# A change to a kernel

A Trainium2 kernel in Tile for eight cores. Each change is traced through the code before it is run; then its result is given, and at the end why.

## The inputs

From the reference program:

~~~python
kernel_name = 'mk_macaron_d1_jaxref_r8_867f2d'
_drawn_inputs = setup_float32
def setup_float32(seed: int=0):
    np.random.seed(seed)
    _w = jnp.asarray
    def _L0_attn_setup():
        import jax, jax.numpy as jnp
        import numpy as np
        B, L, D = (2, 256, 128)
        H, HD = (16, 64)
        LD = 32
        key = jax.random.key(0)
        ks = jax.random.split(key, 6)
        s = lambda fan_in: 1.0 / np.sqrt(fan_in)
        x_bld = jax.random.normal(ks[0], (B, L, D), dtype=jnp.float32)
        Wq = jax.random.normal(ks[1], (D, H, HD), dtype=jnp.float32) * s(D)
        Wkv_down = jax.random.normal(ks[2], (D, LD), dtype=jnp.float32) * s(D)
        Wk_up = jax.random.normal(ks[3], (LD, H, HD), dtype=jnp.float32) * s(LD)
        Wv_up = jax.random.normal(ks[4], (LD, H, HD), dtype=jnp.float32) * s(LD)
        Wout = jax.random.normal(ks[5], (H, HD, D), dtype=jnp.float32) * s(H * HD)
        return {'x_bld': x_bld, 'Wq': Wq, 'Wkv_down': Wkv_down, 'Wk_up': Wk_up, 'Wv_up': Wv_up, 'Wout': Wout}
    _L0_attn_in = _L0_attn_setup()
    def _L0_ffn_setup():
        import jax, jax.numpy as jnp
        import numpy as np
        INT4_QMAX = 7.0
        def simulate_quantize_int4(w):
            scale = jnp.max(jnp.abs(w)) / INT4_QMAX
            q = jnp.clip(jnp.round(w / scale), -8.0, 7.0)
            return q * scale
        key = jax.random.key(0)
        k_x, k_w, k_bias, k_a, k_b = jax.random.split(key, 5)
        d_in, features, rank = (128, 128, 16)
        x = jax.random.normal(k_x, (4, 1024, d_in), dtype=jnp.float32)
        kernel = jax.random.normal(k_w, (d_in, features), dtype=jnp.float32)
        bias = jax.random.normal(k_bias, (features,), dtype=jnp.float32)
        a = jax.random.normal(k_a, (d_in, rank), dtype=jnp.float32) * (1.0 / np.sqrt(d_in))
        b = jax.random.normal(k_b, (rank, features), dtype=jnp.float32) * 0.01
        return {'x': x, 'kernel': kernel, 'bias': bias, 'a': a, 'b': b}
    _L0_ffn_in = _L0_ffn_setup()
    _d = {'L0_attn_x_bld': _L0_attn_in['x_bld'], 'L0_attn_Wq': _L0_attn_in['Wq'], 'L0_attn_Wkv_down': _L0_attn_in['Wkv_down'], 'L0_attn_Wk_up': _L0_attn_in['Wk_up'], 'L0_attn_Wv_up': _L0_attn_in['Wv_up'], 'L0_attn_Wout': _L0_attn_in['Wout'], 'L0_ffn_kernel': _L0_ffn_in['kernel'], 'L0_ffn_bias': _L0_ffn_in['bias'], 'L0_ffn_a': _L0_ffn_in['a'], 'L0_ffn_b': _L0_ffn_in['b']}
    _x0 = _d['L0_attn_x_bld']
    _d['L0_attn_x_bld'] = jax.random.normal(jax.random.fold_in(jax.random.key(0), 1), (16, 512, 128), dtype=_x0.dtype)
    del _x0
    return _d
def setup_float32(seed=0):
    import zlib
    import numpy as np
    out = dict(_drawn_inputs(seed))
    spreads = {}
    factors = {'L0_ffn_a': 8.0, 'L0_ffn_b': 8.0}
    for name, (base, spread) in spreads.items():
        noise = np.random.default_rng([zlib.crc32(name.encode()), seed]).standard_normal(out[name].shape)
        drawn = base * np.exp(spread * noise) if base else spread * noise
        out[name] = jnp.asarray(drawn.astype(out[name].dtype))
    for name, factor in factors.items():
        out[name] = (out[name] * factor).astype(out[name].dtype)
    return out
def setup_inputs():
    return {k: jnp.asarray(v).astype(jnp.bfloat16) for k, v in setup_float32(0).items()}
~~~

## The kernel

This version passes the check below.

~~~python
import concourse.bass as bass
from concourse import mybir
from concourse.libnrt import PhysicalAddress, get_dma_mask_from_physical, logical_to_physical_core_id
BF = mybir.dt.bfloat16
F32 = mybir.dt.float32
ALU = mybir.AluOpType
ACTF = mybir.ActivationFunctionType
AX = mybir.AxisListType
NT = 8
MAGIC = 12582912.0
R7 = 0.14285714924335479736328125
def input_shard_spec():
    return {"L0_attn_x_bld": (("core_a", "core_b", "hbm"), None, None)}
def kernel(tc, ins, outs):
    nc = tc.nc
    out = outs[0]
    x = ins["L0_attn_x_bld"]
    Wq, Wkv = ins["L0_attn_Wq"], ins["L0_attn_Wkv_down"]
    Wk, Wv, Wo = ins["L0_attn_Wk_up"], ins["L0_attn_Wv_up"], ins["L0_attn_Wout"]
    kern, bias, la, lb = ins["L0_ffn_kernel"], ins["L0_ffn_bias"], ins["L0_ffn_a"], ins["L0_ffn_b"]
    V, S, G, PE = nc.vector, nc.scalar, nc.gpsimd, nc.tensor
    with tc.sbuf_pool(name="cst", bufs=1) as cst, \
         tc.sbuf_pool(name="wk", bufs=5) as wk, \
         tc.sbuf_pool(name="pp", bufs=6) as pp, \
         tc.sbuf_pool(name="fb", bufs=2) as fb, \
         tc.psum_pool(name="ps", bufs=2) as ps, \
         tc.psum_pool(name="py", bufs=2) as py, \
         tc.psum_pool(name="pm", bufs=2) as pm:
        def m_tile(shape, dt, name):
            return pm.tile(shape, dt, name=name, tag="m")
        x_sb = cst.tile([128, NT, 128], BF, name="x_sb")
        xv = x.rearrange("b (t p) d -> p (b t) d", p=128)
        kern_sb = cst.tile([128, 128], BF, name="kern_sb")
        wq_sb = cst.tile([128, 8, 128], BF, name="wq_sb")
        wk_sb = cst.tile([32, 8, 128], BF, name="wk_sb")
        a_sb = cst.tile([128, 16], BF, name="a_sb")
        b_sb = cst.tile([16, 128], BF, name="b_sb")
        wkv_sb = cst.tile([128, 32], BF, name="wkv_sb")
        bias_bc = cst.tile([128, 128], BF, name="bias_bc")
        wv_sb = cst.tile([32, 8, 128], BF, name="wv_sb")
        wo_sb = cst.tile([128, 8, 128], BF, name="wo_sb")
        nc.sync.dma_start(out=kern_sb[:], in_=kern[:, :])
        S.dma_start(out=x_sb[:, 0:4, :], in_=xv[:, 0:4, :])
        nc.sync.dma_start(out=a_sb[:], in_=la[:, :])
        S.dma_start(out=wk_sb[:], in_=Wk.rearrange("c (p two) k -> c p (two k)", two=2))
        S.preload_act_table_set("natural_log_exp_and_others")
        nc.sync.dma_start(out=b_sb[:], in_=lb[:, :])
        nc.sync.dma_start(out=wq_sb[:], in_=Wq.rearrange("d (p two) k -> d p (two k)", two=2))
        nc.sync.dma_start(out=wkv_sb[:], in_=Wkv[:, :])
        nc.sync.dma_start(out=bias_bc[:], in_=bias.rearrange("(o f) -> o f", o=1).to_broadcast((128, 128)))
        nc.sync.dma_start(out=x_sb[:, 4:8, :], in_=xv[:, 4:8, :])
        nc.sync.dma_start(out=wv_sb[:], in_=Wv.rearrange("c (p two) k -> c p (two k)", two=2))
        nc.sync.dma_start(out=wo_sb[:], in_=Wo.rearrange("(p two) k o -> (two k) p o", two=2))
        ones = cst.tile([128, 128], BF, name="ones")
        ident = cst.tile([128, 128], BF, name="ident")
        cen = cst.tile([128, 128], BF, name="cen")
        wkT = cst.tile([128, 8, 2, 32], BF, name="wkT")
        wkvZ = cst.tile([128, 640], BF, name="wkvZ")
        eps = cst.tile([128, 1], F32, name="eps")
        mhalf = cst.tile([128, 4], F32, name="mhalf")
        v1 = cst.tile([128, NT, 33], BF, name="v1")
        wvT = cst.tile([128, 8, 128], BF, name="wvT")
        recv = cst.tile([128, 8, NT, 128], BF, name="recv")
        warm = cst.tile([128, 512], BF, name="warm")
        recvx = cst.tile([128, 8, NT, 128], BF, name="recvx")
        recvf = cst.tile([1, 8, 1], F32, name="recvf")
        V.memset(warm[:], 0.0)
        V.memset(ones[:], 1.0)
        G.memset(cen[:], -1.0 / 128)
        G.affine_select(out=ident[:], in_=ones[:], pattern=[[-1, 128]], base=0, channel_multiplier=1,
                        compare_op=ALU.is_equal, fill=0.0)
        G.affine_select(out=cen[:], in_=cen[:], pattern=[[-1, 128]], base=0, channel_multiplier=1,
                        compare_op=ALU.not_equal, fill=127.0 / 128)
        V.memset(wkT[:], 0.0)
        V.memset(wkvZ[:], 0.0)
        V.memset(eps[:], 1e-5)
        V.memset(v1[:], 1.0)
        V.memset(mhalf[:], -0.5)
        G.memset(wvT[:], 0.0)
        G.memset(recvf[:], 0.0)
        x1 = cst.tile([128, NT, 128], BF, name="x1")
        xpb = cst.tile([128, NT, 128], F32, name="xpb")
        x1nT = cst.tile([128, NT, 128], BF, name="x1nT")
        xT = cst.tile([128, NT, 128], BF, name="xT")
        latZ = cst.tile([128, NT, 4, 128], BF, name="latZ")
        lat4 = cst.tile([128, NT, 128], BF, name="lat4")
        wkv4 = cst.tile([128, 4, 32], BF, name="wkv4")
        V.memset(latZ[:, 2:4, :, :], 0.0)
        G.memset(latZ[:, 4:8, :, :], 0.0)
        qT = cst.tile([128, 2, 4, 512], BF, name="qT")
        r_all = cst.tile([128, NT, 16], F32, name="r_all")
        weff = cst.tile([128, 128], BF, name="weff")
        wc = cst.tile([128, 128], BF, name="wc")
        hb = cst.tile([128, 128], BF, name="hb")
        wqk = cst.tile([128, 4, 128], BF, name="wqk")
        wvo = cst.tile([128, 4, 128], BF, name="wvo")
        yn_all = cst.tile([128, NT, 4, 4, 32], BF, name="yn_all")
        def small(n):
            return cst.tile([128, 1], F32, name=n)
        def warm_up(n, cols=512):
            pz = py.tile([128, 512], F32, name="pz", tag="y")
            for _ in range(n):
                PE.matmul(pz[:, 0:cols], warm[:, 0:128], warm[:, 0:cols], start=True, stop=True)
        def stats(src, n, mv):
            st = wk.tile([128, 4, 6], F32, name="st")
            for i in range(n):
                V.bn_stats(out=st[:, i, :], in_=src[:, i, :])
            for i in range(n):
                V.bn_aggr(out=mv[:, i, :], in_=st[:, i, :])
        def rstd(mv, n, on_act):
            ve = wk.tile([128, 4], F32, name="ve")
            rs = wk.tile([128, 4], F32, name="rs")
            if on_act:
                S.activation(ve[:, 0:n], mv[:, 0:n, 1], ACTF.Ln, bias=eps[:])
                S.activation(rs[:, 0:n], ve[:, 0:n], ACTF.Exp, scale=-0.5)
            else:
                G.tensor_scalar(out=ve[:, 0:n], in0=mv[:, 0:n, 1], scalar1=1e-5, scalar2=None, op0=ALU.add)
                G.tensor_tensor(out=rs[:, 0:n], in0=ve[:, 0:n], in1=mhalf[:, 0:n], op=ALU.pow)
            return rs
        def new_mv():
            return wk.tile([128, 4, 2], F32, name="mv")
        def norm(src, mv, rs, i, dst):
            V.tensor_scalar(out=dst, in0=src, scalar1=mv[:, i, 0:1], scalar2=rs[:, i:i + 1],
                            op0=ALU.subtract, op1=ALU.mult)
        def ffn_psum(t, w, xt):
            pf = m_tile([128, 128], F32, "pf")
            PE.matmul(pf[:], xt, w[:], start=True, stop=True)
            return pf
        def put_x1(t, pf, rs):
            V.scalar_tensor_tensor(out=x1[:, t, :], in0=pf[:], scalar=rs, in1=xpb[:, t, :], op0=ALU.mult, op1=ALU.add)
        def q_half(t, h):
            pq = m_tile([128, 2, 128], F32, "pq")
            for i in range(2):
                PE.matmul(pq[:, i, :], wqk[:, 2 * h + i, :], x1nT[:, t, :], start=True, stop=True, skip_group_check=True)
            return pq
        def lat_half(t, h, pool=None):
            pl = m_tile([128, 2, 128], F32, "pl") if pool is None else pool.tile([128, 2, 128], F32, name="pl", tag="y")
            for i in range(2):
                j = 2 * h + i
                PE.matmul(pl[:, i, :], wkvZ[:, j * 128:j * 128 + 128], x1nT[:, t, :], start=True, stop=True,
                          skip_group_check=True)
            return pl
        def v_proj(t):
            pvv = m_tile([128, 32], F32, "pvv")
            PE.matmul(pvv[:], x1nT[:, t, :], wkv_sb[:], start=True, stop=True)
            V.tensor_copy(v1[:, t, 0:32], pvv[:])
        def q_cols(t):
            return qT[:, t // 4, :, (t % 4) * 128:(t % 4) * 128 + 128]
        def bias_add(t0, n):
            G.tensor_tensor(out=xpb[:, t0:t0 + n, :], in0=x_sb[:, t0:t0 + n, :],
                            in1=hb[:].unsqueeze(1).to_broadcast((128, n, 128)), op=ALU.add)
        def front1(t0):
            yield
            ts = slice(t0, t0 + 2)
            c0 = (t0 - 4) * 128
            pf = m_tile([128, 2, 128], F32, "pf2")
            for i in range(2):
                PE.matmul(pf[:, i, :], xT[:, t0 + i, :], wc[:], start=(i == 0), stop=(i == 1), skip_group_check=True)
            for i in range(2):
                put_x1(t0 + i, pf[:, i, :], state["rs4"][:, t0 - 4 + i:t0 - 3 + i])
            if t0 == 6:
                send(5, recvx[:], x1[:])
            yield
            mv = new_mv()
            stats(x1[:, ts, :], 2, mv)
            yield
            rs = rstd(mv, 2, False)
            yield
            xn = wk.tile([128, 2, 128], BF, name="xn4")
            for i in range(2):
                norm(x1[:, t0 + i, :], mv, rs, i, xn[:, i, :])
            yield
            pt2 = m_tile([128, 2, 128], BF, "pt2")
            for i in range(2):
                PE.transpose(pt2[:, i, :], xn[:, i, :], ident[:])
            V.tensor_copy(x1nT[:, ts, :], pt2[:])
            yield
            xf = x1nT[:, ts, :].rearrange("p t c -> p (t c)")
            pl = m_tile([128, 320], F32, "pl4")
            PE.matmul(pl[:, 0:256], wkv4[:].rearrange("p r c -> p (r c)"), xf, start=True, stop=False, skip_group_check=True)
            for i in range(2):
                PE.matmul(pl[:, 256 + 32 * i:288 + 32 * i], x1nT[:, t0 + i, :], wkv_sb[:], start=False, stop=(i == 1),
                          skip_group_check=True)
            V.tensor_copy(lat4[:, ts, :], pl[:, 0:256].rearrange("p (t c) -> p t c", t=2))
            V.tensor_copy(v1[:, ts, 0:32], pl[:, 256:320].rearrange("p (t c) -> p t c", t=2))
            for j in range(4):
                nc.sync.dma_start(out=latZ[32 * j:32 * j + 32, ts, j, :], in_=lat4[32 * j:32 * j + 32, ts, :])
            for g in range(4):
                yield
                pq = m_tile([128, 256], F32, "pq4")
                PE.matmul(pq[:], wqk[:, g, :], xf, start=True, stop=True)
                V.tensor_copy(qT[:, 1, g, c0:c0 + 256], pq[:])
        def y_half(t, h):
            pt = m_tile([128, 2, 128], BF, "pty")
            for g in range(2):
                PE.transpose(pt[:, g, :], yn_all[:, t, 2 * h + g, :, :].rearrange("p a c -> p (a c)"), ident[:])
            return pt
        def first_half(t):
            state["ynT7"] = ynT = cst.tile([128, 1, 4, 128], BF, name="ynT7")
            yield
            V.tensor_copy(ynT[:, 0, 0:2, :], y_half(t, 0)[:])
        def last_tail(t):
            ynT = state["ynT7"]
            yield
            po = m_tile([128, 128], F32, "pox")
            for g in range(2):
                PE.matmul(po[:], ynT[:, 0, g, :], wvo[:, g, :], start=(g == 0), stop=False)
            pt = y_half(t, 1)
            check_ok()
            V.tensor_copy(ynT[:, 0, 2:4, :], pt[:])
            check_send()
            for g in range(2, 4):
                PE.matmul(po[:], ynT[:, 0, g, :], wvo[:, g, :], start=(g == 0), stop=(g == 3))
            x2 = wk.tile([128, 1, 128], BF, name="x2")
            V.tensor_tensor(out=x2[:, 0, :], in0=po[:], in1=x1[:, t, :], op=ALU.add)
            mv = new_mv()
            stats(x2, 1, mv)
            x2b = wk.tile([128, 2, 128], F32, name="x2b")
            G.tensor_tensor(out=x2b[:, 0, :], in0=x2[:, 0, :], in1=hb[:], op=ALU.add)
            pt3 = m_tile([128, 128], BF, "pt3")
            PE.transpose(pt3[:], x2[:, 0, :], ident[:])
            xT3 = wk.tile([128, 2, 128], BF, name="xT3")
            S.copy(xT3[:, 0, :], pt3[:])
            std = wk.tile([128, 1], F32, name="std")
            S.activation(std[:], mv[:, 0, 1:2], ACTF.Sqrt, bias=eps[:])
            rs = wk.tile([128, 4], F32, name="rs")
            V.reciprocal(rs[:, 0:1], std[:])
            pf = m_tile([128, 128], F32, "pf3")
            PE.matmul(pf[:], xT3[:, 0, :], wc[:], start=True, stop=True)
            V.scalar_tensor_tensor(out=recv[:, 0, t, :], in0=pf[:], scalar=rs[:, 0:1], in1=x2b[:, 0, :],
                                   op0=ALU.mult, op1=ALU.add)
        def arms():
            for arm in tc.SwitchCoreId([mybir.EngineType.Pool, mybir.EngineType.SP], n=128):
                rank = arm.logical % 8
                yield arm, rank, [logical_to_physical_core_id(arm.logical - rank + r, trn_type="TRN2") for r in range(8)]
        def send(i, dst, src):
            for arm, rank, phys in arms():
                if rank:
                    pa = PhysicalAddress.from_phys(phys[0])
                    cc.remote_dma(dst[:, rank], src, remote_sem=cc.sems[i], pid=pa.pnc, routing_id=pa.rid,
                                  dma_engine_mask=get_dma_mask_from_physical(phys[rank], phys[0]))
                elif i == 5:
                    cc.wait_entry_barrier(synchronizes=[dst])
                elif i == 6:
                    G.tensor_copy(dst[:, 0], src)
        def take(i, phys, dst):
            total = sum(bin(get_dma_mask_from_physical(phys[r], phys[0])).count("1") for r in range(1, 8))
            cc.wait_inc(cc.sems[i], total, acquire=[dst[:, 1:8]])
        def store(i, ts):
            for arm, rank, phys in arms():
                if rank == 0:
                    take(i, phys, recv[:, :, ts[0]:ts[-1] + 1, :])
                    for t in ts:
                        nc.sync.dma_start(out=ov[:, :, t, :], in_=recv[:, :, t, :])
        def check_ok():
            ok = cst.tile([128, NT, 16], F32, name="ok")
            okb = cst.tile([128, 128], BF, name="okb")
            state["okb"] = okb
            V.tensor_scalar(out=ok[:], in0=r_all[:], scalar1=1e-20, scalar2=1e20, op0=ALU.max, op1=ALU.min)
            V.tensor_tensor(out=okb[:], in0=ok[:].rearrange("p t h -> p (t h)"),
                            in1=r_all[:].rearrange("p t h -> p (t h)"), op=ALU.is_equal)
        def check_send():
            pn = py.tile([1, 128], F32, name="pn", tag="y")
            PE.matmul(pn[:], ones[:, 0:1], state["okb"][:], start=True, stop=True)
            low = cst.tile([1, 1], F32, name="low")
            V.tensor_reduce(out=low[:], in_=pn[:], axis=AX.X, op=ALU.min)
            flag = cst.tile([1, 1], F32, name="flag")
            V.tensor_scalar(out=flag[:], in0=low[:], scalar1=127.5, scalar2=None, op0=ALU.is_lt)
            send(6, recvf[:], flag[:])
        def tail(ts):
            n, t0 = len(ts), ts[0]
            ynT = wk.tile([128, 2, 4, 128], BF, name="ynT")
            for k, t in enumerate(ts):
                yield
                pt = m_tile([128, 4, 128], BF, "pty")
                for g in range(4):
                    PE.transpose(pt[:, g, :], yn_all[:, t, g, :, :].rearrange("p a c -> p (a c)"), ident[:])
                V.tensor_copy(ynT[:, k, :, :], pt[:])
            for k, t in enumerate(ts):
                yield
                if k == 0:
                    po = m_tile([128, 2, 128], F32, "pox")
                for g in range(4):
                    PE.matmul(po[:, k, :], ynT[:, k, g, :], wvo[:, g, :], start=(g == 0), stop=(g == 3),
                              skip_group_check=True)
            x2 = wk.tile([128, 2, 128], BF, name="x2")
            V.tensor_tensor(out=x2[:, 0:n, :], in0=po[:, 0:n, :], in1=x1[:, t0:t0 + n, :], op=ALU.add)
            mv = new_mv()
            stats(x2, n, mv)
            x2b = wk.tile([128, 2, 128], F32, name="x2b")
            hbb = hb[:].unsqueeze(1).to_broadcast((128, n, 128))
            if n == 2:
                rs = rstd(mv, n, False)
            if t0 != 2:
                G.tensor_tensor(out=x2b[:, 0:n, :], in0=x2[:, 0:n, :], in1=hbb, op=ALU.add)
            yield
            if t0 == 2:
                G.tensor_tensor(out=x2b[:, 0:n, :], in0=x2[:, 0:n, :], in1=hbb, op=ALU.add)
            pt3 = m_tile([128, 2, 128], BF, "pt3")
            for k in range(n):
                PE.transpose(pt3[:, k, :], x2[:, k, :], ident[:])
            xT3 = wk.tile([128, 2, 128], BF, name="xT3")
            V.tensor_copy(xT3[:, 0:n, :], pt3[:, 0:n, :])
            yield
            if n == 1:
                rs = rstd(mv, n, True)
            pf = m_tile([128, 2, 128], F32, "pf3")
            for k in range(n):
                PE.matmul(pf[:, k, :], xT3[:, k, :], wc[:], start=True, stop=True, skip_group_check=True)
            for k, t in enumerate(ts):
                V.scalar_tensor_tensor(out=recv[:, 0, t, :], in0=pf[:, k, :], scalar=rs[:, k:k + 1], in1=x2b[:, k, :],
                                       op0=ALU.mult, op1=ALU.add)
            send(t0 // 2, recv[:, :, t0:t0 + n, :], recv[:, 0, t0:t0 + n, :])
            if t0 == 6:
                return
            yield
            store(t0 // 2, ts)
        chunks = []
        for t in range(NT):
            for jp in range(2):
                kbs = list(range(t % 4))
                kbs.insert(1 if t == NT - 1 and jp == 1 else len(kbs), t % 4)
                for i, kb in enumerate(kbs):
                    chunks.append((t // 4, t % 4, jp, kb, i == 0, i == len(kbs) - 1))
        state = {}
        def emit_S(c, before_exp=None, after_mm=None):
            b, qt, jp, kb, first, last = c
            s = ps.tile([128, 4, 2, 128], F32, name="s")
            for j in range(4):
                PE.matmul(s[:, j, :, :], latZ[:, b * 4 + kb, j, :],
                          qT[:, b, jp * 2:jp * 2 + 2, qt * 128:qt * 128 + 128], start=True, stop=True,
                          skip_group_check=True)
            if after_mm:
                after_mm()
            if before_exp:
                before_exp()
            p = pp.tile([128, 4, 2, 128], BF, name="p")
            S.activation(p[:], s[:], ACTF.Exp, scale=0.125)
            if kb == qt:
                G.affine_select(out=p[:], in_=p[:], pattern=[[0, 8], [1, 128]], base=0, channel_multiplier=-1,
                                compare_op=ALU.is_ge, fill=0.0)
            return p
        def emit_AV(c, p):
            b, qt, jp, kb, first, last = c
            t = b * 4 + qt
            if first:
                state["y", t, jp] = py.tile([128, 2, 4, 33], F32, name="y")
            y, yn = state["y", t, jp], yn_all[:, t, :, :, :]
            for g in range(2):
                for j in range(4):
                    PE.matmul(y[:, g, j, :], p[:, j, g, :], v1[:, b * 4 + kb, :],
                              start=first and g == 0 and j == 0, stop=last and g == 1 and j == 3,
                              skip_group_check=True)
            if last:
                rr = r_all[:, t, jp * 8:jp * 8 + 8].rearrange("p (g j) -> p g j", g=2)
                V.reciprocal(rr, y[:, :, :, 32])
                V.tensor_tensor(out=yn[:, jp * 2:jp * 2 + 2, :, :], in0=y[:, :, :, 0:32],
                                in1=rr.unsqueeze(3).to_broadcast((128, 2, 4, 32)), op=ALU.mult)
                if jp == 0 and t == 7:
                    add("t7a", first_half(t))
                if jp == 1:
                    if t in (1, 3, 5):
                        add("t%d" % t, tail((t - 1, t)))
                    elif t >= 6:
                        add("t%d" % t, tail((t,)) if t == 6 else last_tail(t))
        early = {4: "f2"}
        table = {
            3: "f2 f2", 4: "f2 f3", 6: "f3", 7: "f3", 8: "f3 f4", 9: "f4", 10: "f3 f4", 11: "f3 w", 12: "f4 f6", 13: "f4 f6",
            14: "f6 t1", 15: "f4 f4", 16: "f4 t1 f6", 17: "f4 f4", 18: "f6", 19: "w", 20: "f6", 21: "f6 w",
            22: "f6", 23: "f6", 24: "f6", 25: "t1", 26: "t1", 27: "t3", 28: "t3", 29: "t3", 30: "t1 t3", 31: "t5",
            32: "t1", 33: "t5 t3", 34: "t5 t3", 35: "t5", 36: "t6 t1", 37: "t5 t6", 38: "t5 t6", 39: "t3", 40: "t7a", 41: "t5 t6", 42: "t7",
        }
        tasks = {}
        def run(name):
            if next(tasks[name], False) is False:
                del tasks[name]
        def add(name, gen):
            tasks[name] = gen
            next(gen)
        ov = out.rearrange("(r b) (t p) d -> p r (b t) d", r=8, p=128)
        with tc.collective(replica_groups=[list(range(8))], shared_outs=[recv[:], recvx[:], recvf[:]], sems=7) as cc:
          with tc.manual_schedule(engines={mybir.EngineType.PE, mybir.EngineType.Activation, mybir.EngineType.DVE,
                                           mybir.EngineType.SP, mybir.EngineType.Pool}):
            amax = cst.tile([128, 1], BF, name="amax")
            warm_up(4)
            warm_up(1, 256)
            V.tensor_reduce(out=amax[:], in_=kern_sb[:], axis=AX.X, op=ALU.max, apply_absolute_value=True)
            pa = m_tile([1, 128], BF, "pa")
            PE.transpose(pa[:], amax[:], ident[:])
            gmax = cst.tile([1, 1], BF, name="gmax")
            V.tensor_reduce(out=gmax[:], in_=pa[:], axis=AX.X, op=ALU.max)
            warm_up(1)
            pg = m_tile([128, 1], F32, "pg")
            PE.matmul(pg[:], ones[0:1, :], gmax[:], start=True, stop=True)
            pat = m_tile([16, 128], BF, "pat")
            PE.transpose(pat[:], a_sb[:], ident[:])
            aT = cst.tile([16, 128], BF, name="aT")
            S.mul(aT[:], pat[:], 0.5)
            pk = ps.tile([128, 8, 32], BF, name="pk", tag="s")
            for i in range(8):
                PE.transpose(pk[:, i, :], wk_sb[:, i, :], ident[0:32, 0:32])
            S.copy(wkT[0:64, :, 0, :], pk[0:64, :, :])
            S.copy(wkT[64:128, :, 1, :], pk[64:128, :, :])
            ptx = m_tile([128, 3, 128], BF, "ptx3")
            for i in range(1, 4):
                PE.transpose(ptx[:, i - 1, :], x_sb[:, i, :], ident[:])
            warm_up(2, 256)
            rg, gm, s0, e0, e1, scale = small("rg"), small("gm"), small("s0"), small("e0"), small("e1"), small("scale")
            rinv, d0, d1, nd, hs = small("rinv"), small("d0"), small("d1"), small("nd"), small("hs")
            q0 = cst.tile([128, 128], F32, name="q0")
            q1 = cst.tile([128, 128], F32, name="q1")
            V.tensor_copy(gm[:], pg[:])
            V.reciprocal(rg[:], pg[:])
            V.tensor_scalar(out=s0[:], in0=gm[:], scalar1=R7, scalar2=None, op0=ALU.mult)
            V.tensor_scalar(out=rinv[:], in0=rg[:], scalar1=7.0, scalar2=None, op0=ALU.mult)
            V.scalar_tensor_tensor(out=e0[:], in0=s0[:], scalar=-8.0, in1=gm[:], op0=ALU.mult, op1=ALU.add)
            V.tensor_scalar(out=q0[:], in0=kern_sb[:], scalar1=rinv[:], scalar2=384.0, op0=ALU.mult, op1=ALU.add)
            V.tensor_tensor(out=e1[:], in0=e0[:], in1=s0[:], op=ALU.add)
            mv0 = new_mv()
            stats(x_sb[:, 0:1, :], 1, mv0)
            rs0 = rstd(mv0, 1, True)
            S.mul(hb[:], bias_bc[:], 0.5)
            xn0 = cst.tile([128, 128], BF, name="xn0")
            G.tensor_scalar(out=xn0[:], in0=x_sb[:, 0, :], scalar1=mv0[:, 0, 0:1], scalar2=rs0[:, 0:1],
                            op0=ALU.subtract, op1=ALU.mult)
            bias_add(0, 1)
            bias_add(1, 3)
            S.copy(xT[:, 1:4, :], ptx[:])
            wqT = cst.tile([128, 8, 128], BF, name="wqT")
            for half in range(2):
                pt = ps.tile([128, 4, 128], BF, name="ptq", tag="s")
                for i in range(4):
                    PE.transpose(pt[:, i, :], wq_sb[:, half * 4 + i, :], ident[:])
                S.copy(wqT[:, half * 4:half * 4 + 4, :], pt[:])
            V.scalar_tensor_tensor(out=scale[:], in0=e1[:], scalar=R7, in1=s0[:], op0=ALU.mult, op1=ALU.add)
            V.tensor_scalar(out=q0[:], in0=q0[:], scalar1=-384.0, scalar2=None, op0=ALU.add)
            V.scalar_tensor_tensor(out=d0[:], in0=scale[:], scalar=-8.0, in1=gm[:], op0=ALU.mult, op1=ALU.add)
            V.tensor_scalar(out=hs[:], in0=scale[:], scalar1=0.5, scalar2=None, op0=ALU.mult)
            V.tensor_tensor(out=d1[:], in0=d0[:], in1=scale[:], op=ALU.add)
            V.tensor_tensor(out=nd[:], in0=d1[:], in1=rg[:], op=ALU.mult)
            V.scalar_tensor_tensor(out=q1[:], in0=q0[:], scalar=nd[:], in1=q0[:], op0=ALU.mult, op1=ALU.add)
            warm_up(1, 256)
            pt0 = m_tile([128, 128], BF, "pt0")
            PE.transpose(pt0[:], xn0[:], ident[:])
            S.copy(xT[:, 0, :], pt0[:])
            pab = m_tile([128, 128], F32, "pab")
            PE.matmul(pab[:], aT[:], b_sb[:], start=True, stop=True)
            V.tensor_scalar(out=q1[:], in0=q1[:], scalar1=MAGIC, scalar2=-MAGIC, op0=ALU.add, op1=ALU.add)
            V.tensor_scalar(out=q1[:], in0=q1[:], scalar1=-8.0, scalar2=7.0, op0=ALU.max, op1=ALU.min)
            pw = ps.tile([128, 8, 64], F32, name="pw", tag="s")
            for i in range(8):
                PE.matmul(pw[:, i, :], wqT[:, i, :], wkT[:, i, :, :], start=(i == 0), stop=(i == 7), skip_group_check=True)
            S.copy(wqk[:], pw[:].rearrange("p (g i) c -> p g (i c)", g=4))
            V.scalar_tensor_tensor(out=weff[:], in0=q1[:], scalar=hs[:], in1=pab[:], op0=ALU.mult, op1=ALU.add)
            warm_up(2, 128)
            pf0 = ffn_psum(0, weff, xT[:, 0, :])
            pc = m_tile([128, 128], F32, "pc")
            PE.matmul(pc[:], cen[:], weff[:], start=True, stop=True)
            warm_up(3, 256)
            S.copy(wc[:], pc[:])
            def wv_heads(par):
                pv = m_tile([128, 4, 32], BF, "pv")
                for k in range(4):
                    PE.transpose(pv[:, k, :], wv_sb[:, 2 * k + par, :], ident[0:32, 0:32])
                return pv
            def wv_copy(copy, pv, par):
                for hh in range(2):
                    copy(wvT[hh * 64:hh * 64 + 64, par::2, par * 64 + hh * 32:par * 64 + hh * 32 + 32],
                         pv[hh * 64:hh * 64 + 64, :, :])
            pv0 = wv_heads(0)
            mv1, mva, mvb, mv2, mvc = (cst.tile([128, 4, 2], F32, name="mvh%d" % i) for i in range(5))
            st1, st2, stc = (cst.tile([128, 4, 6], F32, name="sth%d" % i) for i in range(3))
            mv4 = cst.tile([128, 4, 2], F32, name="mv4")
            st4 = cst.tile([128, 4, 6], F32, name="st4")
            xn2 = cst.tile([128, 4, 128], BF, name="xn2")
            V.bn_stats(out=st1[:, 0, :], in_=x_sb[:, 1, :])
            V.bn_stats(out=st1[:, 1, :], in_=x_sb[:, 2, :])
            V.tensor_tensor(out=x1[:, 0, :], in0=pf0[:], in1=xpb[:, 0, :], op=ALU.add)
            V.tensor_copy(wkvZ[:].rearrange("p (r z) -> p r z", z=160)[:, :, 0:32],
                          wkv_sb[:].unsqueeze(1).to_broadcast((128, 4, 32)))
            V.bn_stats(out=st2[:, 0, :], in_=x1[:, 0, :])
            V.tensor_copy(wkv4[:], wkv_sb[:].unsqueeze(1).to_broadcast((128, 4, 32)))
            V.bn_aggr(out=mva[:, 0, :], in_=st2[:, 0, :])
            V.bn_stats(out=st1[:, 2, :], in_=x_sb[:, 3, :])
            for i in range(3):
                V.bn_aggr(out=mv1[:, i, :], in_=st1[:, i, :])
            V.bn_stats(out=st4[:, 0, :], in_=x_sb[:, 4, :])
            rsa = rstd(mva, 1, True)
            rs1 = rstd(mv1, 3, True)
            wv_copy(S.copy, pv0, 0)
            pf = py.tile([128, 3, 128], F32, name="pf123", tag="y")
            for i in range(3):
                PE.matmul(pf[:, i, :], xT[:, 1 + i, :], wc[:], start=(i == 0), stop=(i == 2), skip_group_check=True)
            ptx4 = ps.tile([128, 4, 128], BF, name="ptx4", tag="s")
            for i in range(4):
                PE.transpose(ptx4[:, i, :], x_sb[:, 4 + i, :], ident[:])
            warm_up(3, 256)
            norm(x1[:, 0, :], mva, rsa, 0, xn2[:, 0, :])
            put_x1(1, pf[:, 0, :], rs1[:, 0:1])
            V.bn_stats(out=st4[:, 1, :], in_=x_sb[:, 5, :])
            V.bn_stats(out=stc[:, 0, :], in_=x1[:, 1, :])
            V.bn_aggr(out=mvb[:, 0, :], in_=stc[:, 0, :])
            pt2 = m_tile([128, 128], BF, "pt2")
            PE.transpose(pt2[:], xn2[:, 0, :], ident[:])
            warm_up(2, 256)
            S.copy(x1nT[:, 0, :], pt2[:])
            pls = ps.tile([128, 2, 4, 128], F32, name="pls", tag="s")
            pqs = [m_tile([128, 2, 128], F32, "pqs") for _ in range(2)]
            def lat0(h):
                for i in range(2):
                    j = 2 * h + i
                    PE.matmul(pls[:, h, i, :], wkvZ[:, j * 128:j * 128 + 128], x1nT[:, 0, :],
                              start=(i == 0), stop=(i == 1), skip_group_check=True)
            def q0(h):
                for i in range(2):
                    PE.matmul(pqs[h][:, i, :], wqk[:, 2 * h + i, :], x1nT[:, 0, :], start=(i == 0), stop=(i == 1),
                              skip_group_check=True)
            S.copy(xT[:, 4:6, :], ptx4[:, 0:2, :])
            q0(0)
            S.copy(xT[:, 6:8, :], ptx4[:, 2:4, :])
            lat0(0)
            lat0(1)
            q0(1)
            warm_up(3, 256)
            S.copy(q_cols(0)[:, 0:2, :], pqs[0][:])
            V.tensor_copy(latZ[:, 0, 2:4, :], pls[:, 1, 0:2, :])
            S.copy(latZ[:, 0, 0:2, :], pls[:, 0, 0:2, :])
            V.tensor_copy(q_cols(0)[:, 2:4, :], pqs[1][:])
            rsb = rstd(mvb, 1, True)
            put_x1(2, pf[:, 1, :], rs1[:, 1:2])
            norm(x1[:, 1, :], mvb, rsb, 0, xn2[:, 1, :])
            stats(x1[:, 2:3, :], 1, mv2)
            rs2 = rstd(mv2, 1, False)
            p_0 = emit_S(chunks[0])
            pt2 = py.tile([128, 128], BF, name="pt2b", tag="y")
            PE.transpose(pt2[:], xn2[:, 1, :], ident[:])
            V.tensor_copy(x1nT[:, 1, :], pt2[:])
            pqh = []
            p_1 = emit_S(chunks[1], lambda: S.copy(q_cols(1)[:, 0:2, :], pqh[0][:]),
                         lambda: pqh.extend(q_half(1, h) for h in range(2)))
            put_x1(3, pf[:, 2, :], rs1[:, 2:3])
            pls = [lat_half(1, h, py) for h in range(2)]
            V.tensor_copy(latZ[:, 1, 0:2, :], pls[0][:])
            V.tensor_copy(latZ[:, 1, 2:4, :], pls[1][:])
            V.bn_stats(out=stc[:, 1, :], in_=x1[:, 3, :])
            norm(x1[:, 2, :], mv2, rs2, 0, xn2[:, 2, :])
            V.bn_aggr(out=mvc[:, 0, :], in_=stc[:, 1, :])
            rsc = rstd(mvc, 1, False)
            def make_wvo():
                yield
                wv_copy(V.tensor_copy, wv_heads(1), 1)
                for h in range(2):
                    yield
                    po = m_tile([128, 2, 128], F32, "po")
                    for i in range(4):
                        PE.matmul(po[:, i // 2, :], wvT[:, 4 * h + i, :], wo_sb[:, 4 * h + i, :], start=(i == 0),
                                  stop=(i == 3), skip_group_check=True)
                    V.tensor_copy(wvo[:, 2 * h:2 * h + 2, :], po[:])
            def front0(t):
                if t == 3:
                    yield
                    norm(x1[:, t, :], mvc, rsc, 0, xn2[:, t, :])
                    yield
                    pt2 = m_tile([128, 128], BF, "pt2")
                    PE.transpose(pt2[:], xn2[:, t, :], ident[:])
                    V.tensor_copy(x1nT[:, t, :], pt2[:])
                yield
                pl = m_tile([128, 128], F32, "pl3")
                PE.matmul(pl[:], wkv4[:].rearrange("p r c -> p (r c)"), x1nT[:, t, :], start=True, stop=True)
                V.tensor_copy(lat4[:, t, :], pl[:])
                for j in range(4):
                    nc.sync.dma_start(out=latZ[32 * j:32 * j + 32, t, j, :], in_=lat4[32 * j:32 * j + 32, t, :])
                for h in range(2):
                    yield
                    V.tensor_copy(q_cols(t)[:, 2 * h:2 * h + 2, :], q_half(t, h)[:])
                yield
                v_proj(t)
            add("f2", front0(2))
            add("f3", front0(3))
            add("f4", front1(4))
            add("f6", front1(6))
            add("w", make_wvo())
            pend = [(chunks[0], p_0), (chunks[1], p_1)]
            LAG = 3
            for i, c in enumerate(chunks):
                if i < 2:
                    continue
                p = emit_S(c)
                pend.append((c, p))
                if i == 2:
                    V.tensor_copy(q_cols(1)[:, 2:4, :], pqh[1][:])
                    v_proj(0)
                    v_proj(1)
                if i == 3:
                    pt2 = m_tile([128, 128], BF, "pt2")
                    PE.transpose(pt2[:], xn2[:, 2, :], ident[:])
                    V.tensor_copy(x1nT[:, 2, :], pt2[:])
                for name in early.get(i, "").split():
                    run(name)
                if i == 6:
                    for k in range(2, 4):
                        V.bn_stats(out=st4[:, k, :], in_=x_sb[:, 4 + k, :])
                    for k in range(4):
                        V.bn_aggr(out=mv4[:, k, :], in_=st4[:, k, :])
                    state["rs4"] = rstd(mv4, 4, False)
                if i == 4:
                    bias_add(4, 2)
                if i == 10:
                    bias_add(6, 2)
                if len(pend) > LAG:
                    emit_AV(*pend.pop(0))
                for name in table.get(i, "").split():
                    run(name)
            while pend:
                i += 1
                if len(pend) == 3:
                    warm_up(1, 512)
                if len(pend) == 1:
                    S.preload_act_table_set("sqrt_and_others")
                emit_AV(*pend.pop(0))
                for name in table.get(i, "").split():
                    run(name)
            while tasks:
                run(next(iter(tasks)))
            send(4, recv[:, :, 7, :], recv[:, 0, 7, :])
            G.tensor_copy(recvx[:, 0, :, :], x1[:])
            for arm, rank, phys in arms():
                if rank == 0:
                    take(3, phys, recv[:, :, 6, :])
                    nc.sync.dma_start(out=ov[:, :, 6, :], in_=recv[:, :, 6, :])
                    nc.sync.dma_start(out=ov[:, 0, 7, :], in_=recv[:, 0, 7, :])
                    take(5, phys, recvx[:])
                    take(6, phys, recvf[:])
                    take(4, phys, recv[:, :, 7, :])
                    nc.sync.dma_start(out=ov[:, 1:8, 7, :], in_=recv[:, 1:8, 7, :])
            anyf = cst.tile([1, 1], mybir.dt.int32, name="anyf")
            V.tensor_reduce(out=anyf[:], in_=recvf[:], axis=AX.XY, op=ALU.max)
        def safe_attention():
            xv1 = recvx[:].rearrange("p r (b t) d -> p (r b) t d", b=2)
            fv = out.rearrange("b (t p) d -> p b t d", p=128)
            with tc.For_i(0, 16, 1) as bi:
                xb = fb.tile([128, 4, 128], BF, name="xb")
                V.tensor_copy(xb[:].unsqueeze(1), xv1[:, bass.ds(bi, 1), :, :])
                mv = new_mv()
                stats(xb, 4, mv)
                rs = rstd(mv, 4, False)
                fo = fb.tile([128, 4, 128], BF, name="fo")
                for t in range(4):
                    xn = fb.tile([128, 128], BF, name="xn")
                    norm(xb[:, t, :], mv, rs, t, xn[:])
                    pt = m_tile([128, 128], BF, "ptn")
                    PE.transpose(pt[:], xn[:], ident[:])
                    V.tensor_copy(x1nT[:, t, :], pt[:])
                    for h in range(2):
                        V.tensor_copy(q_cols(t)[:, 2 * h:2 * h + 2, :], q_half(t, h)[:])
                        V.tensor_copy(latZ[:, t, 2 * h:2 * h + 2, :], lat_half(t, h)[:])
                    v_proj(t)
                for t in range(4):
                    for h in range(16):
                        g, j = h // 4, h % 4
                        sp = ps.tile([128, 4, 128], F32, name="sp", tag="s")
                        PE.matmul(sp[:], q_cols(t)[:, g, :], latZ[:, 0:4, j, :], start=True, stop=True)
                        sc = fb.tile([128, 512], F32, name="sc")
                        S.mul(sc[:], sp[:].rearrange("p k c -> p (k c)"), 0.125)
                        G.affine_select(out=sc[:], in_=sc[:], pattern=[[-1, 512]], base=128 * t, channel_multiplier=1,
                                        compare_op=ALU.is_ge, fill=-3.3895313892515355e38)
                        nm = fb.tile([128, 1], F32, name="nm")
                        V.tensor_reduce(out=nm[:], in_=sc[:], axis=AX.X, op=ALU.max, negate=True)
                        pr = fb.tile([128, 4, 128], BF, name="pr")
                        S.activation(pr[:].rearrange("p k c -> p (k c)"), sc[:], ACTF.Exp, bias=nm[:])
                        pt = m_tile([128, 4, 128], BF, "ptp")
                        for k in range(4):
                            PE.transpose(pt[:, k, :], pr[:, k, :], ident[:])
                        prT = fb.tile([128, 4, 128], BF, name="prT")
                        V.tensor_copy(prT[:], pt[:])
                        yp = py.tile([128, 33], F32, name="yp", tag="y")
                        for k in range(4):
                            PE.matmul(yp[:], prT[:, k, :], v1[:, k, :], start=(k == 0), stop=(k == 3))
                        rd = fb.tile([128, 1], F32, name="rd")
                        V.reciprocal(rd[:], yp[:, 32:33])
                        V.tensor_scalar(out=yn_all[:, t, g, j, :], in0=yp[:, 0:32], scalar1=rd[:], scalar2=None, op0=ALU.mult)
                    pt = m_tile([128, 4, 128], BF, "pty")
                    for g in range(4):
                        PE.transpose(pt[:, g, :], yn_all[:, t, g, :, :].rearrange("p a c -> p (a c)"), ident[:])
                    ynT = fb.tile([128, 4, 128], BF, name="ynTf")
                    V.tensor_copy(ynT[:], pt[:])
                    po = m_tile([128, 128], F32, "pof")
                    for g in range(4):
                        PE.matmul(po[:], ynT[:, g, :], wvo[:, g, :], start=(g == 0), stop=(g == 3))
                    x2 = fb.tile([128, 1, 128], BF, name="x2f")
                    V.tensor_tensor(out=x2[:, 0, :], in0=po[:], in1=xb[:, t, :], op=ALU.add)
                    mv2 = new_mv()
                    stats(x2, 1, mv2)
                    rs2 = rstd(mv2, 1, False)
                    x2b = fb.tile([128, 128], F32, name="x2bf")
                    G.tensor_tensor(out=x2b[:], in0=x2[:, 0, :], in1=hb[:], op=ALU.add)
                    pt3 = m_tile([128, 128], BF, "pt3f")
                    PE.transpose(pt3[:], x2[:, 0, :], ident[:])
                    xT3 = fb.tile([128, 128], BF, name="xT3f")
                    V.tensor_copy(xT3[:], pt3[:])
                    pf = m_tile([128, 128], F32, "pff")
                    PE.matmul(pf[:], xT3[:], wc[:], start=True, stop=True)
                    V.scalar_tensor_tensor(out=fo[:, t, :], in0=pf[:], scalar=rs2[:, 0:1], in1=x2b[:], op0=ALU.mult, op1=ALU.add)
                nc.sync.dma_start(out=fv[:, bass.ds(bi, 1), :, :], in_=fo[:].unsqueeze(1))
        fr = nc.values_load(anyf[:], min_val=0, max_val=1)
        with tc.If(fr > 0, preferred_fallthrough_block=False):
            safe_attention()
~~~

## The check

Each version is built for the chip and then run in the instruction-level simulator with its race detector on. The run must end, and the outputs must be finite and agree with the reference within bounds. A version can fail by a data race, a semaphore race, a deadlock, NaN or inf, wrong values, a read of memory that it has not written, or a refusal by the build. The simulator fills memory that was never written with NaN and refuses most reads of bytes that still belong to an earlier tile. Tile gives a tile its slot at its first write; tiles of one tag take their slots in the order in which the code first writes them, while other ready work may be reordered; a deadlock over slots is found when the kernel is built.

## Change 1, to the kernel above

~~~diff
--- before.py
+++ after.py
@@ -199,6 +199,8 @@
             state["ynT7"] = ynT = cst.tile([128, 1, 4, 128], BF, name="ynT7")
             yield
             V.tensor_copy(ynT[:, 0, 0:2, :], y_half(t, 0)[:])
+            check_clamp(slice(0, 120))
+            check_same(slice(0, 120))
         def last_tail(t):
             ynT = state["ynT7"]
             yield
@@ -206,7 +208,9 @@
             for g in range(2):
                 PE.matmul(po[:], ynT[:, 0, g, :], wvo[:, g, :], start=(g == 0), stop=False)
             pt = y_half(t, 1)
-            check_ok()
+            check_clamp(slice(120, 128))
+            run("t6")
+            check_same(slice(120, 128))
             V.tensor_copy(ynT[:, 0, 2:4, :], pt[:])
             check_send()
             for g in range(2, 4):
@@ -252,16 +256,16 @@
                     take(i, phys, recv[:, :, ts[0]:ts[-1] + 1, :])
                     for t in ts:
                         nc.sync.dma_start(out=ov[:, :, t, :], in_=recv[:, :, t, :])
-        def check_ok():
-            ok = cst.tile([128, NT, 16], F32, name="ok")
-            okb = cst.tile([128, 128], BF, name="okb")
-            state["okb"] = okb
-            V.tensor_scalar(out=ok[:], in0=r_all[:], scalar1=1e-20, scalar2=1e20, op0=ALU.max, op1=ALU.min)
-            V.tensor_tensor(out=okb[:], in0=ok[:].rearrange("p t h -> p (t h)"),
-                            in1=r_all[:].rearrange("p t h -> p (t h)"), op=ALU.is_equal)
+        ok = cst.tile([128, 128], F32, name="ok")
+        okb = cst.tile([128, 128], BF, name="okb")
+        r_flat = r_all[:].rearrange("p t h -> p (t h)")
+        def check_clamp(cs):
+            V.tensor_scalar(out=ok[:, cs], in0=r_flat[:, cs], scalar1=1e-20, scalar2=1e20, op0=ALU.max, op1=ALU.min)
+        def check_same(cs):
+            V.tensor_tensor(out=okb[:, cs], in0=ok[:, cs], in1=r_flat[:, cs], op=ALU.is_equal)
         def check_send():
             pn = py.tile([1, 128], F32, name="pn", tag="y")
-            PE.matmul(pn[:], ones[:, 0:1], state["okb"][:], start=True, stop=True)
+            PE.matmul(pn[:], ones[:, 0:1], okb[:], start=True, stop=True)
             low = cst.tile([1, 1], F32, name="low")
             V.tensor_reduce(out=low[:], in_=pn[:], axis=AX.X, op=ALU.min)
             flag = cst.tile([1, 1], F32, name="flag")
@@ -368,7 +372,7 @@
             3: "f2 f2", 4: "f2 f3", 6: "f3", 7: "f3", 8: "f3 f4", 9: "f4", 10: "f3 f4", 11: "f3 w", 12: "f4 f6", 13: "f4 f6",
             14: "f6 t1", 15: "f4 f4", 16: "f4 t1 f6", 17: "f4 f4", 18: "f6", 19: "w", 20: "f6", 21: "f6 w",
             22: "f6", 23: "f6", 24: "f6", 25: "t1", 26: "t1", 27: "t3", 28: "t3", 29: "t3", 30: "t1 t3", 31: "t5",
-            32: "t1", 33: "t5 t3", 34: "t5 t3", 35: "t5", 36: "t6 t1", 37: "t5 t6", 38: "t5 t6", 39: "t3", 40: "t7a", 41: "t5 t6", 42: "t7",
+            32: "t1", 33: "t5 t3", 34: "t5 t3", 35: "t5", 36: "t6 t1", 37: "t5 t6", 38: "t5 t6", 39: "t3 t7a", 41: "t5", 42: "t7",
         }
         tasks = {}
         def run(name):
@@ -504,12 +508,15 @@
             PE.transpose(pt2[:], xn2[:, 0, :], ident[:])
             warm_up(2, 256)
             S.copy(x1nT[:, 0, :], pt2[:])
-            pls = ps.tile([128, 2, 4, 128], F32, name="pls", tag="s")
-            pqs = [m_tile([128, 2, 128], F32, "pqs") for _ in range(2)]
+            pqs, pls = [None] * 2, [None] * 2
+            pls[0] = ps.tile([128, 2, 128], F32, name="pls", tag="s")
+            pqs[1] = ps.tile([128, 2, 128], F32, name="pqs", tag="s")
+            pqs[0] = m_tile([128, 2, 128], F32, "pqs")
+            pls[1] = m_tile([128, 2, 128], F32, "pls")
             def lat0(h):
                 for i in range(2):
                     j = 2 * h + i
-                    PE.matmul(pls[:, h, i, :], wkvZ[:, j * 128:j * 128 + 128], x1nT[:, 0, :],
+                    PE.matmul(pls[h][:, i, :], wkvZ[:, j * 128:j * 128 + 128], x1nT[:, 0, :],
                               start=(i == 0), stop=(i == 1), skip_group_check=True)
             def q0(h):
                 for i in range(2):
@@ -523,8 +530,8 @@
             q0(1)
             warm_up(3, 256)
             S.copy(q_cols(0)[:, 0:2, :], pqs[0][:])
-            V.tensor_copy(latZ[:, 0, 2:4, :], pls[:, 1, 0:2, :])
-            S.copy(latZ[:, 0, 0:2, :], pls[:, 0, 0:2, :])
+            V.tensor_copy(latZ[:, 0, 2:4, :], pls[1][:])
+            S.copy(latZ[:, 0, 0:2, :], pls[0][:])
             V.tensor_copy(q_cols(0)[:, 2:4, :], pqs[1][:])
             rsb = rstd(mvb, 1, True)
             put_x1(2, pf[:, 1, :], rs1[:, 1:2])
@@ -590,7 +597,6 @@
                 if i == 2:
                     V.tensor_copy(q_cols(1)[:, 2:4, :], pqh[1][:])
                     v_proj(0)
-                    v_proj(1)
                 if i == 3:
                     pt2 = m_tile([128, 128], BF, "pt2")
                     PE.transpose(pt2[:], xn2[:, 2, :], ident[:])
@@ -605,6 +611,7 @@
                     state["rs4"] = rstd(mv4, 4, False)
                 if i == 4:
                     bias_add(4, 2)
+                    v_proj(1)
                 if i == 10:
                     bias_add(6, 2)
                 if len(pend) > LAG:
~~~

### Trace

**1. Inventory, in diff order.**
- `first_half`: adds `check_clamp(slice(0, 120))` and `check_same(slice(0, 120))`, on `ok`, `okb`, `r_all`.
- `last_tail`: `check_ok()` becomes clamp on columns 120:128, then `run("t6")`, then compare on 120:128, all between `pt = y_half(t, 1)` and the copy out of `pt`.
- `ok` and `okb` become `cst` tiles made up front; `r_flat` is a view of `r_all`; `check_send` reads `okb` directly.
- `table`: `t7a` moves from 40 to 39; `t6` leaves 41.
- Warm-up tiles: `pls` was one two-bank tile of tag "s". Now `pls[0]`, `pqs[1]` use tag "s", and `pqs[0]`, `pls[1]` use tag "m". `lat0` and the two `latZ` copies follow.
- `v_proj(1)` moves from i == 2 to i == 4.

**2. Do the first 120 flag columns exist when read?** Column = 16t + h.
- Chunk counts for t = 0..3 are 2, 4, 6, 8, and the same again for t = 4..7, so there are 40 chunks. Trip i ≥ 3 pops chunk i−3.
- t = 6 ends at chunk 31 (i = 34), filling columns up to 111. Tile 7 with jp 0 is chunks 32..35, and its last is popped at i = 38, filling 112..119.
- `add("t7a", first_half(t))` also happens at i = 38. At i = 39 the table resumes it, and the clamp and compare read 0..119. All were written by earlier `V.reciprocal(rr, ...)`.
- Columns 120..127 come from chunk 39, popped at i = 42 before `t7` runs. Both `okb` ranges together cover what `PE.matmul(pn[:], ones[:, 0:1], okb[:], ...)` reads. The shapes [128, 120] and [128, 8] match on both sides, and all operands are SBUF. Nothing is missing here.

**3. Warm-up slots.** Does tag "s" (2 slots) or tag "m" (2 slots) run out?
- First writes go `q0(0)`: `pqs[0]` (m); `lat0(0)`: `pls[0]` (s); `lat0(1)`: `pls[1]` (m); `q0(1)`: `pqs[1]` (s).
- Before them tag "s" held `pw`, drained by `S.copy(wqk[:], ...)`, and `ptx4`, drained by the two `S.copy(xT[:, 4:6...])` and `S.copy(xT[:, 6:8...])`, both written ahead of `lat0(0)`.
- Tag "m" held `pv0`, drained by `wv_copy(S.copy, pv0, 0)`, and `pt2`, drained by `S.copy(x1nT[:, 0, :], pt2[:])`. Both drains precede `q0(0)`.
- Afterwards all four are copied out before `emit_S(chunks[0])`. Each tile is 1 KiB, within one bank. In each, `start` falls on the first matmul only; the second finds clear bits in its own columns and overwrites, as the Trainium skill's PSUM page describes. This hunk holds.

**4. `v_proj(1)` at i == 4.** `v1[:, 1, 0:32]` is first read for kb = 1 of t = 1, which is chunk 3, popped at i = 6. At i = 4 the pop is chunk 1 (kb = 0). The write comes two trips early enough, and `pvv` is drained at once by its copy.

**5. Where does `t6` stand when `last_tail` resumes it?**
- `tail((6,))` is added at i = 34 and stops at its first yield. Runs: 36 (transposes and `ynT`), 37 (`po`, `x2`, `mv`, `x2b`), 38 (`pt3`, `xT3`), then it is parked at the last yield.
- Table 41 is now only "t5", so the name is still in `tasks` at 42, and `run("t6")` finds it.
- That run emits `rstd(mv, 1, True)`, then `pf = m_tile([128, 2, 128], F32, "pf3")`, `PE.matmul(pf[:, k, :], xT3[:, k, :], wc[:], ...)`, the `V.scalar_tensor_tensor` reading `pf`, and `send(3, ...)`. It returns, and `del tasks["t6"]` is clean.
- Its Ln and Exp now follow `S.preload_act_table_set("sqrt_and_others")`. The ScalarE page says the back end puts a load before every activation that needs one, so this costs time only.

**6. How many "m" tiles are live at that point?** Pool `pm` has `bufs=2`, and every `m_tile` uses tag "m".
- `po = m_tile([128, 128], F32, "pox")` is first written by the matmuls g = 0, 1 of `last_tail`. It is still needed: matmuls g = 2, 3 add to it, and `V.tensor_tensor(out=x2[:, 0, :], in0=po[:], ...)` reads it. Slot one.
- `pt = y_half(t, 1)` is first written by two transposes. Its only reader is `V.tensor_copy(ynT[:, 0, 2:4, :], pt[:])`, which stands after `check_same(slice(120, 128))`. Slot two.
- `pf` of `t6` is then a third "m" tile, first written before either release.

In the old order `t6` finished at i = 41, before `po` existed, and only DVE check work stood in this gap.

**7. Can either slot come free before `pf` needs it?** The block is under `tc.manual_schedule` naming PE, Activation, DVE, SP and Pool, so the written order on those engines stands.
- DVE order: clamp 120:128; `scalar_tensor_tensor` of `t6` (reads `pf`); compare 120:128; `tensor_copy` from `pt`; later `tensor_tensor` from `po`.
- PE order: `po` g = 0, 1; two transposes into `pt`; matmul into `pf`; the `pn` matmul; `po` g = 2, 3.

If `pf` takes `pt`'s slot, its matmul waits for the DVE copy from `pt`. That copy sits behind the DVE instruction reading `pf`, which waits for the `pf` matmul. The cycle is closed.

If `pf` takes `po`'s slot, its matmul waits for the DVE read of `po`. That needs matmuls g = 2, 3, which stand behind the `pf` matmul on PE. This is also a cycle.

**8. Is there a spare bank or another way out?** Tag "s" tiles reach 4 KiB, so two slots take 4 banks; `py` takes 2 and `pm` 2. That is all 8 banks, and `bufs=2` fixes the slot count anyway. `pn` uses tag "y" and does not help. The cycle depends on no timing.

**9. Weighing.** The split flag check, the warm-up tiles and the moved `v_proj(1)` all hold. The nested `run("t6")` asks for a third tile of a two-slot tag while both holders are released only by later instructions on the same queues. This is certain on every schedule and should surface as a slot deadlock when the kernel is built, before any value is computed.

Verdict before the run: it deadlocks (chance of passing: 4 in 100).

### Result

The version deadlocked.

~~~text
concourse.bass_interp.DeadlockException: Deadlock detected!
Tile pf3_2067 (needed by I-2068, InstMatmult from kernel.py::313) is waiting for a slot of tag 'm' of pool 'pm' (bufs=2); all of that tag's slots are held by pox_2056, pty_2059.
If the tiles on a line above must be live at the same time, raise bufs= for their tag or give some of them another tag.
Core 0, ins I-2069, InstTensorScalarPtr from kernel.py::315 deadlocked waiting for instruction I-2068, InstMatmult from kernel.py::313 to complete in instruction I-2069
Core 0, ins I-2070, BassTileSwitchBlock from kernel.py::237 deadlocked waiting for instruction I-2069, InstTensorScalarPtr from kernel.py::315 to complete in instruction I-2070
Core 0, ins I-2183, InstTensorTensor from kernel.py::265 deadlocked waiting for instruction I-2069, InstTensorScalarPtr from kernel.py::315 to start in instruction I-2183
Core 0, ins I-2184, InstTensorCopy from kernel.py::214 deadlocked waiting for instruction I-2183, InstTensorTensor from kernel.py::265 to start in instruction I-2184
Core 0, ins I-2186, InstMatmult from kernel.py::268 deadlocked waiting for instruction I-2183, InstTensorTensor from kernel.py::265 to complete in instruction I-2186
Core 0, ins I-2186, InstMatmult from kernel.py::268 deadlocked waiting for instruction I-2068, InstMatmult from kernel.py::313 to start in instruction I-2186
Core 0, ins I-2188, InstTensorReduce from kernel.py::270 deadlocked waiting for instruction I-2186, InstMatmult from kernel.py::268 to complete in instruction I-2188
Core 0, ins I-2188, InstTensorReduce from kernel.py::270 deadlocked waiting for instruction I-2184, InstTensorCopy from kernel.py::214 to start in instruction I-2188
Core 0, ins I-2190, InstTensorScalarPtr from kernel.py::272 deadlocked waiting for instruction I-2188, InstTensorReduce from kernel.py::270 to complete in instruction I-2190
Core 0, ins I-2191, BassTileSwitchBlock from kernels/tile_ow
~~~

## Trying a fix

Steps 6 and 7 found this fault: I-2068, the matmul into pf3_2067, wants a third slot of tag 'm' while pox_2056 and pty_2059 hold both, and I-2069, I-2183 and I-2184 form the chain back to pty_2059. A repair must place pf3 outside tag 'm' and can leave run("t6") between clamp and compare.

~~~diff
--- before.py
+++ after.py
@@ -309,5 +309,8 @@
             if n == 1:
                 rs = rstd(mv, n, True)
-            pf = m_tile([128, 2, 128], F32, "pf3")
+            if t0 == 6:
+                pf = py.tile([128, 2, 128], F32, name="pf3", tag="y")
+            else:
+                pf = m_tile([128, 2, 128], F32, "pf3")
             for k in range(n):
                 PE.matmul(pf[:, k, :], xT3[:, k, :], wc[:], start=True, stop=True, skip_group_check=True)
~~~

At i = 42 both slots of tag "y" are free or freed by earlier work: tile 7's last y is read by DVE before t7 resumes, and pz has no reader. Then pf3 and pn fit into the two slots; pf3 is 1 KiB, so PSUM stays at 8 banks. The new risk is a fault hidden by the deadlock, such as the late Ln and Exp after the Sqrt preload or the regrouped warm-up tiles; both look sound. Chance of passing: 88 in 100.

The patched version passed the check.

The run confirms that both slot cycles are gone and that the outputs pass; the patched version was not run on a chip. The patch cures the fault and keeps the whole change, `run("t6")` between clamp and compare included. It puts one more tile into tag "y". "A repair must place pf3 outside tag 'm'" is false: `run("t6")` after the copy out of `pt` would also free a slot, untried.

## Why change 1 failed

The deciding rule is that a tile waits for a slot of its own tag until every use of an earlier holder is done; it comes from the code's `bufs=2` and from the message. `tc.manual_schedule` keeps the written order on PE and DVE, so no reordering can free a slot. In the starting kernel the table ran `t6` at 41 and `last_tail` at 42, so `pf` was read before `po` existed.

On a chip. The build stops while the instructions are being ordered, so no program exists and nothing reaches a chip.

The trace in hindsight. Steps 6 and 7 decided it, and both hold: three live "m" tiles against two slots, and a closed order whichever slot is taken. The branch through the slot of `po` is read from the code; the message does not print that link.

The patched version keeps the split flag check, the warm-up tiles and the moved `v_proj(1)`. Its pass agrees with steps 2, 3 and 4 in the simulator, though no run tested those hunks alone. It also agrees with step 5: the Ln and Exp of `t6` after the Sqrt preload did no harm there.

To carry over. When a generator's stage is run from inside another under a manual schedule, count the tiles of each tag still unreleased at the call plus those the stage first writes. If that exceeds `bufs`, check for each holder whether its release stands behind an instruction that waits for the new tile, or depends on one through another queue. If this is so for every holder, no slot comes free.
